# A change to a kernel

A Trainium2 kernel in raw Bass. Each change is traced through the code before it is run; then its result is given, and at the end why.

## The inputs

From the reference program:

~~~python
kernel_name = 'mk_perceiver_d1_seqx_r2_0e7c76'
~~~

The reference program's inputs, by name, type and shape:

~~~text
x: float32 [8, 128, 512]
ctx_1024: float32 [8, 2048, 512]
L0_xattn_wq: float32 [512, 512]
L0_xattn_wk: float32 [512, 512]
L0_xattn_wv: float32 [512, 512]
L0_xattn_wo: float32 [512, 512]
L0_xattn_rel_bias: float32 [32, 16]
L0_attn_ln1_w: float32 [512]
L0_attn_ln2_w: float32 [512]
L0_attn_Wq: float32 [512, 512]
L0_attn_Wk: float32 [512, 512]
L0_attn_Wv: float32 [512, 512]
L0_attn_Wg: float32 [512, 512]
L0_attn_Wo: float32 [512, 512]
L0_attn_gamma: float32 [16]
L0_attn_gn_w: float32 [512]
L0_attn_gn_b: float32 [512]
L0_attn_gate_w: float32 [1408, 512]
L0_attn_up_w: float32 [1408, 512]
L0_attn_down_w: float32 [512, 1408]
L0_ffn_w_router: float32 [512, 8]
L0_ffn_b_router: float32 [8]
L0_ffn_w1: float32 [8, 512, 2048]
L0_ffn_b1: float32 [8, 2048]
L0_ffn_w2: float32 [8, 2048, 512]
L0_ffn_b2: float32 [8, 512]
~~~

## The kernel

This version passes the check below. Parts that the changes do not touch are left out, as marked.

~~~python
from contextlib import ExitStack
import concourse.bass as bass
from concourse import mybir
F32 = mybir.dt.float32
F32R = mybir.dt.float32r
I32 = mybir.dt.int32
U32 = mybir.dt.uint32
ALU = mybir.AluOpType
ACT = mybir.ActivationFunctionType
AX = mybir.AxisListType
P = 128
B, T, D = 8, 128, 512
SRC = 2048
H, DH = 16, 32
DC = D // P
HG = P // DH
G = H // HG
CS = 512
C = SRC // CS
ST = CS // P
# ... lines 21 to 29 left out
RING_BANKS = 5
LAG = C * G
LAST_T = B * C * G
# ... lines 33 to 46 left out
TURN_STEP = LAST_T - HALF
SHIFT0_FREE = LAST_T + G + 1
MOMENT_STEP2 = SHIFT0_FREE + 1
ROOT_STEP2 = MOMENT_STEP2 + HALF - 1
DECAY_STEP = LAST_T + 9
TURN_STEP2 = STEPS - HALF
TURN_AT = {TURN_STEP + b: b for b in range(HALF)} | {TURN_STEP2 + b: HALF + b for b in range(HALF - 1)}
PARTS = (slice(0, HALF), slice(HALF, LAST), slice(LAST, B))
FRONT_MOMENTS = (2 * HALF, 2 * LAST + 2, 2 * B + 4)
FRONT_SCALES = tuple(n + 2 for n in FRONT_MOMENTS)
ITEM_IN = {1: (0, 16), 2: (0, 32), 3: (1, 16), 4: (0, 48), 5: (1, 32), 6: (0, 64)}
ITEMS = (("Wk", 0), ("Wq", 1), ("Wv", 0), ("Wg", 1), ("Wk", 2), ("Wq", 0), ("Wo", 0))
JOBS = ([(0, g, 0) for g in range(G)] + [(1, g, 0) for g in range(G)] + [(2, b, 0) for b in range(HALF)]
        + [(3, g, 0) for g in range(G)] + [(2, b, 1) for b in range(HALF)] + [(4, g, 1) for g in range(G)]
        + [(5, g, 1) for g in range(G)] + [(3, g, 1) for g in range(G)])
TAIL_JOBS = 4 * G
SPLIT_AT = {LAST_T + t0 + c // 2: [(i, c), (i, c + 1)] for i, t0 in ((1, 1), (2, 5), (3, 8)) for c in (0, 2)}
SUM_FROM = LAST * C * G + G
OUT_BANKS = (4, 6, 0, 1, 2, 3, 7, 6)
Z_BANKS = (4, 5, 0, 1)
def main_scores(t):
    return min(t - 1, 2 * (t - FIRST_SCORES))
def of_batches(t, first):
    i = t - first
# ... lines 71 to 76 stand in the diff
    stamp = {at: -1 for at in range(POOL_BANKS)}
    for t in range(STEPS):
        main = t < LAST_T
        ring = range(POOL_BANKS if main else RING_BANKS)
        side = ring if main else (RING_BANKS,)
        turn = [(("st", HG * (t - LAG) + j), ring) for j in range(HG) if 0 <= t - LAG < LAST_T]
# ... lines 83 to 89 stand in the diff
            turn.append((("table", 0), ring))
        if t in TURN_AT and not main:
            turn.append((("h", TURN_AT[t]), ring))
        i = of_batches(t, SHIFT_STEP)
        if i is not None and i < B * G:
            turn.append((("spread", i), side))
        if t == STD_STEP + 1:
            turn += [(("x", b), ring) for b in range(B)]
        if 0 <= t - Q_STEP < B:
            turn.append((("q", t - Q_STEP), ring))
        i = t - WO_STEP
        output = [(("out", i // (C * G)), side)] * (i >= 0 and i % (C * G) == 0 and i // (C * G) < B - 1)
        if not late_values(t):
            turn += output
        for a in list(SCORES_EARLY.get(t, ())) + [main_scores(t)] * (FIRST_SCORES <= t <= LAST_T):
            turn += [(("s", HG * a + j), ring) for j in range(HG)]
        if late_values(t):
            turn += [(("v", t), ring)] + output
        i = of_batches(t, TOTAL_STEP)
        if i is not None and i < (B - 1) * G:
            turn.append((("sum", i), side))
        for n, (key, banks) in enumerate(turn):
            at = min(banks, key=lambda x: stamp[x])
            place[key] = at
# ... lines 114 to 117 left out
POOL_BANKS = 7
# ... lines 119 to 133 left out
def mixer_phase(nc, env):
# ... lines 135 to 137 left out
    with ExitStack() as ctx:
        def sb(name, shape, dt=F32):
            return ctx.enter_context(nc.sbuf_tensor(name, shape, dt))
        def sem(name):
            return ctx.enter_context(nc.semaphore(name))
# ... lines 143 to 145 left out
        wkv_hi, wkv_lo = [w[:].rearrange("p s c n -> p (s c) n") for w in (w_hi, w_lo)]
        ctx_hi, ctx_lo = [h[:].rearrange("p f c b t -> p f c (b t)") for h in (h_hi, h_lo)]
        raw = sb("ctx_raw", [P, 2, CS])
        k = sb("k", [P, C, G, CS])
        v = arena[:, 4096:14336].rearrange("p (c s d) -> p c s d", c=C + 1, s=ST)
        q = sb("q", [P, 3, G, T])
        bias = x_res[:, 0:4].rearrange("p b d -> p (b d)").rearrange("p (u j w) -> p u j w", u=2, j=HG)
        shift0 = x_res[:, 4:8].rearrange("p b d -> p (b d)").rearrange("p (u j s t) -> p u j s t", u=2, j=HG, s=2)
        pT = sb("probT", [P, 2, HG, ST, T])
        shift = z[:, 0:4].rearrange("p b d -> p (b d)").rearrange("p (g j t) -> p g j t", g=G, j=HG)
        total = z[:, 4:8].rearrange("p b d -> p (b d)").rearrange("p (g j t) -> p g j t", g=G, j=HG)
        aT = sb("aT", [P, G, T])
        wo = arena[:, 14336:16384].rearrange("p (g d) -> p g d", g=G)
        x_row = arena[:, 16384:16896]
        ones = sb("att_ones", [P, DH])
        negm = sb("negm", [P, C, H])
        mneg = sb("mneg", [P, H])
        stats = sb("stats", [P, B, 6])
        mv = sb("mv", [P, B, 2])
        std = sb("std", [P, 2, B])
        eps = sb("eps", [P, 2])
        relb = sb("relb", [NB, H])
        ctx_in = [sem(f"ctx_in{i}") for i in range(2)]
        q_in = [sem(f"q_in{i}") for i in range(3)]
        bias_in = [sem(f"bias_in{i}") for i in range(2)]
        shift0_in = [sem(f"shift0_in{i}") for i in range(2)]
# ... lines 172 to 177 stand in the diff
        h_hi_done, h_lo_done, wo_mm, x_in, x_done = (sem("h_hi_done"), sem("h_lo_done"), sem("wo_mm"), sem("x_row_in"),
                                                     sem("x_row_done"))
        table_mm, table_done, table_out = sem("table_mm"), sem("table_done"), sem("table_out")
        copied = sem("copied")
        q_mm, q_done, q_kept = sem("q_mm"), sem("q_done"), sem("q_kept")
        ctx_hi_done, ctx_lo_done = sem("ctx_hi_done"), sem("ctx_lo_done")
        kv_mm, kv_out = sem("kv_mm"), sem("kv_out")
        s_mm, biased, max_done, row_max = sem("s_mm"), sem("biased"), sem("max_done"), sem("row_max")
        shift_mm, shift_out, shift0_done = sem("shift_mm"), sem("shift_out"), sem("shift0_done")
        st_mm, shifted, exp_done = sem("st_mm"), sem("shifted"), sem("exp_done")
        o_mm, o_done = sem("o_mm"), sem("o_done")
        add_step = sem("add_step")
        total_mm, rinv_done = sem("total_mm"), sem("rinv_done")
        x_stored = sem("x_stored")
        res_in = [sem(f"r_res_in{i}") for i in range(2)]
        const_in = sem("r_const_in")
        item_in = [sem(f"r_item_in{i}") for i in range(2)]
        item_hi, item_lo = sem("r_item_hi"), sem("r_item_lo")
        front = sem("r_front")
        decay_step, decay_exp = sem("r_decay_step"), sem("r_decay_exp")
        proj_mm, proj_out, gate_done = sem("r_proj_mm"), sem("r_proj_out"), sem("r_gate_done")
        sc_mm, p_done, y_mm, y_out = sem("r_s_mm"), sem("r_p_done"), sem("r_y_mm"), sem("r_y_out")
        pair_step, norm_mm, norm_step, norm_root = sem("r_pair_step"), sem("r_norm_mm"), sem("r_norm_step"), sem("r_norm_root")
        scaled, gated, y_hi_done = sem("r_scaled"), sem("r_gated"), sem("r_y_hi")
# ... lines 202 to 207 left out
        w_raw = v[:, 1:3].rearrange("p c s d -> p (c s) d")
        ctx0 = normal_q
# ... lines 210 to 218 left out
        def slot(part):
            return part.rearrange("p g s -> p (g s)")
# ... lines 221 to 257 left out
        def cols(f):
            return slice(f * HALF * G, (f + 1) * HALF * G)
        with nc.Block() as block:
            @block.sync
            def _(sp):
                def load_ctx(m):
                    if m >= DC + 2:
                        sp.wait_ge(ctx_lo_done, m - 1)
                    n, i = divmod(m, DC)
                    b, c = divmod(n, C)
                    sp.dma_start(raw[:, m % 2], env["ctxT"][b, :, i, c * CS:(c + 1) * CS]).then_inc(ctx_in[m % 2], 16)
                def keep_q(b):
                    sp.wait_ge(q_done, b + 1)
                    sp.dma_start(env["q_dram"][b], q_home[b]).then_inc(x_stored if b == B - 1 else q_kept, 16)
                def load_q(b):
                    sp.wait_ge(st_mm, (b - 2) * C * H)
                    if b < B - 1:
                        sp.wait_ge(q_kept, 16 * (B - 4))
                    else:
                        sp.wait_ge(x_stored, 16)
                    sp.dma_start(q[:, b % 3], env["q_dram"][b]).then_inc(q_in[b % 3], 16)
                def table_rows(g):
                    return bass.AP(env["table_dram"].tensor, 1 + g * HG * BL, [[1, P], [BL, HG], [1, BW]])
                def load_bias(i):
                    if i >= 2:
                        sp.wait_ge(biased, HG * (i - 1))
                    sp.dma_start(bias[:, i % 2], table_rows(i % G)).then_inc(bias_in[i % 2], 16)
                def load_shift0(i):
                    if i < 2:
                        sp.wait_ge(q_mm, B)
                    else:
                        last = (i - 2) // G * C * G + (i - 2) % G
                        sp.wait_ge(shifted, HG * (last + 1))
                    sp.dma_start(shift0[:, i % 2].rearrange("p j s t -> p j (s t)"), table_rows(i % G)
                                 ).then_inc(shift0_in[i % 2], 16)
                def load_item(i):
# ... lines 294 to 301 stand in the diff
                for i in range(2):
                    half = slice(i * B // 2, (i + 1) * B // 2)
                    sp.dma_start(xs[:, half], env["x"].rearrange("b t d -> t b d")[:, half]).then_inc(xs_in[i], 16)
                sp.dma_start(ident[:], env["ident_in"][:]).then_inc(ident_in, 16)
                sp.dma_start(ln1[:], env["ln1"]).then_inc(ident_in, 16)
                load_ctx(DC)
                load_ctx(DC + 1)
                sp.dma_start(wq, env["wq"].rearrange("(c p) n -> p c n", p=P)).then_inc(wq_in, 16)
                sp.wait_ge(table_done, 2)
                sp.dma_start(env["table_dram"][:], table).then_inc(table_out, 16)
                load_ctx(DC + 2)
                sp.wait_ge(table_out, 16)
                load_bias(0)
                load_bias(1)
                load_ctx(DC + 3)
                sp.dma_start(wo[:], env["wo"].rearrange("(c p) n -> p c n", p=P)).then_inc(wo_in, 16)
                for t in range(STEPS):
                    n, g = divmod(t, G)
                    b, a = divmod(t, C * G)
                    if t >= 2 and t + DC + 2 < B * C * DC:
                        load_ctx(t + DC + 2)
                    if 3 <= t - Q_STEP < B:
                        keep_q(t - Q_STEP)
                    if t == RATE_STEP:
                        sp.wait_ge(turned, B)
# ... lines 327 to 352 left out
                    if t == TURN_STEP:
                        sp.wait_ge(st_mm, (LAST - 1) * C * H)
                        sp.dma_start(first_raw[HALF - 1], env["Wk"].rearrange("(c p) n -> p c n", p=P)[:, HALF - 1]
                                     ).then_inc(rk_in[1], 16)
                    if TURN_STEP < t < TURN_STEP + HALF:
                        c = t - TURN_STEP - 1
                        sp.wait_ge(turned, B + c + 1)
                        sp.dma_start(first_raw[c], env["Wk"].rearrange("(c p) n -> p c n", p=P)[:, c]
                                     ).then_inc(rk_in[c % 2], 16)
                    if t == LAST_T + 1:
                        sp.wait_ge(ctx_lo_done, B * C * DC)
# ... lines 364 to 387 left out
                for n, (i0, i1) in enumerate(PIECES):
                    for j, name in enumerate(("gate", "up")):
                        part = slice(i0 * P, i1 * P)
                        sp.dma_start(gu_raw[:, j, :, part], env[name].rearrange("(c p) n -> p c n", p=P)[:, :, part]
                                     ).then_inc(piece_in[n], 16)
            @block.gpsimd
            def _(pool):
                def low_part(n, i):
                    pool.wait_ge(ctx_hi_done, n * DC + i + 1)
                    pool.tensor_tensor(ctx_lo[:, n % 2, i, :], raw[:, i % 2] if n else ctx0[:, i],
                                       ctx_hi[:, n % 2, i, :].bitcast(F32), ALU.subtract).then_inc(ctx_lo_done, 1)
# ... lines 399 to 404 left out
                def add_up(u):
# ... lines 406 to 414 left out
                    for i, part in enumerate(parts):
                        pool.wait_ge(add_step, adds_done(u) - len(parts) + i)
                        pool.tensor_tensor(total[:, g], total[:, g], part, ALU.add).then_inc(add_step, 1)
# ... lines 418 to 449 left out
                                   ).then_inc(decay_step, 1)
                item_low(4)
                pool.wait_ge(res_in[0], 32)
                pool.wait_ge(item_lo, 5 * DC)
                pool.wait_ge(front, FRONT_SCALES[0])
                for b in range(HALF):
                    base(b)
                item_low(5)
                for b in range(HALF):
                    gate_lo(b)
                item_low(6)
                pool.wait_ge(item_lo, 7 * DC)
                pool.wait_ge(front, FRONT_SCALES[2])
                for b in range(HALF, B):
                    base(b)
                for b in range(HALF, B):
                    gate_lo(b)
                pool.wait_ge(gu_hi_done, 1)
                for j in range(2):
                    sub = pool.tensor_tensor(gu_lo[:, 0, j], gu_raw[:, j, :, 0:P], gu_hi[:, 0, j].bitcast(F32), ALU.subtract)
                sub.then_inc(gu_lo_done, 1)
            @block.scalar
            def _(act):
                def high_part(n, i):
# ... lines 474 to 487 stand in the diff
                        act.wait_ge(q_kept, 16 * (B - 4))
# ... lines 489 to 495 stand in the diff
                def exponent(u):
                    for j in range(0, HG, 2):
                        act.wait_ge(shifted, HG * u + j + 2)
                        act.activation(pT[:, u % 2, j:j + 2], pT[:, u % 2, j:j + 2], ACT.Exp).then_inc(exp_done, 1)
# ... lines 500 to 509 stand in the diff
                    if b:
                        act.wait_ge(shifted, HG * (C * G * b - G + g + 1))
                    act.activation(shift[:, g], home("spread", i)[:].rearrange("p (j t) -> p j t", j=HG), ACT.Copy
                                   ).then_inc(shift_out, 1)
                def rates():
                    act.wait_ge(decay_step, 1)
                    act.activation(rate_tmp[:, 48:64], rate_tmp[:, 32:48], ACT.Exp, scale=-1.0).then_inc(decay_exp, 1)
                    act.wait_ge(decay_exp, 1)
                    act.activation(rate_tmp[:, 64:80], rate_tmp[:, 48:64], ACT.Ln, bias=1.0).then_inc(decay_exp, 1)
                def roots(i):
                    part = PARTS[i]
                    act.wait_ge(front, FRONT_MOMENTS[i])
                    act.activation(r_small[:, 0, part], r_mv[:, part, 1], ACT.Sqrt, bias=r_eps[:, 0:1]).then_inc(std_done, 1)
                    act.activation(r_small[:, 3, part], r_mv[:, part, 1], ACT.Sqrt, bias=r_eps[:, 2:3], scale=1.0 + 1e-6
                                   ).then_inc(std_done, 1)
                def high_h(b):
                    src = home("h", b) if b < LAST else misc
                    if b == 0:
                        act.wait_ge(kv_mm, 2 * TURN_STEP)
                    if b == HALF:
                        act.wait_ge(kv_mm, 2 * LAST_T)
                    act.wait_ge(turned, B + b + 1)
                    for c in range(DC):
                        cp = act.activation(h_of(h_hi, b)[:, c, :], src[:, c * T:(c + 1) * T], ACT.Copy, scale=ln1[:, c:c + 1])
                    cp.then_inc(h_hi_done, 1)
                def item_high(i, c):
                    if c == 0:
                        if i == 0:
                            act.wait_ge(kv_mm, 2 * LAST_T - 1)
                        elif i == 1:
                            act.wait_ge(kv_mm, 2 * LAST_T)
                        else:
                            act.wait_ge(proj_mm, (0, 0, 4, 8, 16, 20, 28)[i])
                    if i == 0:
                        act.wait_ge(rk_in[0], 48)
                        act.wait_ge(rk_in[1], 48)
                    else:
                        act.wait_ge(item_in[ITEM_IN[i][0]], ITEM_IN[i][1])
                    act.activation(item_w[i][0][:, c, :], raw_of(i, c), ACT.Copy).then_inc(item_hi, 1)
                def keep_job(n):
                    item, g, f = JOBS[n]
                    act.wait_ge(proj_mm, n + 1)
                    if n == 0:
                        act.wait_ge(o_mm, C * G * LAST)
                    elif n in (4, 8, 12, 16):
                        act.wait_ge(st_mm, HG * (LAST_T - LAG + n))
                    elif n == 20:
                        act.wait_ge(o_mm, LAST_T)
                    elif n == 28:
                        act.wait_ge(sc_mm, HALF)
                    src = job_bank(n)[:]
                    if item == 2:
                        act.activation(v_ret[f][:, g, :], src, ACT.Copy).then_inc(proj_out, 1)
                    else:
                        dst = (kT, qT, None, gT, kT, qT)[item][f][:, g]
                        act.activation(dst, src.rearrange("p (b t) -> p b t", b=HALF),
                                       ACT.Sigmoid if n >= 28 else ACT.Copy).then_inc(proj_out, 1)
                def keep_y(b):
                    act.wait_ge(y_mm, b + 1)
                    if b == 0:
                        act.wait_ge(wo_mm, B)
                    act.activation(yT[b // HALF][:, :, b % HALF, :], o_bank[:].rearrange("p (g t) -> p g t", g=G), ACT.Copy
                                   ).then_inc(y_out, 1)
# ... lines 573 to 575 left out
                                   ).then_inc(norm_root, 1)
                def gate_hi(b):
                    act.wait_ge(gated, b + 1)
                    if b == 0:
                        act.wait_ge(proj_mm, 24)
                    act.activation(h_of(h_hi, b), yT[b // HALF][:, :, b % HALF, :], ACT.Copy).then_inc(y_hi_done, 1)
                def squares(b):
                    act.wait_ge(o_out, b + 1)
                    act.activation(square[:, b, :], z[:, b, :], ACT.Square, accum_out=z_rms[:, 0, b:b + 1]
                                   ).then_inc(sq_done, 1)
                def z_roots(b0):
                    act.wait_ge(sq_done, b0 + 2)
                    act.activation(z_rms[:, 1, b0:b0 + 2], z_rms[:, 0, b0:b0 + 2], ACT.Sqrt, bias=r_eps[:, 1:2],
                                   scale=1.0 / D).then_inc(std_done, 1)
                def scale_y(b):
                    y = yT[1][:, :, b - HALF, :]
                    for g in range(G):
                        m = b * G + g
                        sc = act.activation(y[:, g, :], y[:, g, :], ACT.Identity, scale=rows[:, 4, m:m + 1],
                                            bias=rows[:, 5, m:m + 1])
                    sc.then_inc(scaled, 1)
                def high_z(b):
                    act.wait_ge(z_turned, b + 1)
                    for c in range(DC):
# ... lines 600 to 609 stand in the diff
                        keep_shift((B - 1) * G + G - 2)
                    if 0 <= t - LAG < LAST_T:
# ... lines 612 to 618 stand in the diff
                    if t == LAST_T - 1:
                        item_high(0, 0)
# ... lines 621 to 627 stand in the diff
                    i = t - SHIFT_STEP
                    if i >= 0 and i % (C * G) < G and i // (C * G) < B and t != LAST_T:
                        keep_shift(i // (C * G) * G + i % (C * G))
                    if t == LAST_T - 1:
                        item_high(0, 2)
                        item_high(0, 3)
                    if 0 <= t - Q_STEP < B:
                        keep_query(t - Q_STEP)
                    if t == STD_STEP:
                        act.wait_ge(moments, 2 * B + 1)
                        act.activation(std[:, 0, :], mv[:, :, 1], ACT.Sqrt, bias=eps[:, 0:1]).then_inc(std_done, 1)
                    if t == RATE_STEP + 2:
                        rates()
                    if t == ROOT_STEP:
                        roots(0)
                    if t == ROOT_STEP2:
                        roots(1)
                    for i, c in SPLIT_AT.get(t, ()):
                        item_high(i, c)
                    if t == DECAY_STEP + 2:
                        act.wait_ge(decay_step, 3)
                        act.activation(decay[:], decay[:], ACT.Exp).then_inc(decay_exp, 1)
                keep_job(16)
                for c in range(DC):
# ... lines 652 to 698 left out
                for j in range(2):
                    cp = act.activation(gu_hi[:, 0, j], gu_raw[:, j, :, 0:P], ACT.Copy)
# ... lines 701 to 705 left out
            def _(dve):
# ... lines 707 to 725 left out
                def maxima(a):
# ... lines 727 to 740 left out
                    if c == C - 1:
                        hs = slice(HG * g, HG * g + HG)
# ... lines 743 to 772 left out
                def scales(i):
                    part = PARTS[i]
                    dve.wait_ge(std_done, 2 * i + 3)
                    dve.reciprocal(r_small[:, 1, part], r_small[:, 0, part]).then_inc(front, 1)
                    dve.reciprocal(r_small[:, 6, part], r_small[:, 3, part]).then_inc(front, 1)
# ... lines 778 to 793 left out
                def low_weights(i):
                    for c in range(i * DC, (i + 1) * DC):
                        dve.wait_ge(w_hi_done, c + 1)
                        dve.tensor_tensor(wkv_lo[:, c, :], w_raw[:, c, :], wkv_hi[:, c, :].bitcast(F32), ALU.subtract
                                          ).then_inc(w_lo_done, 1)
# ... lines 799 to 821 left out
                def spreads(f):
                    part, mean = cols(f), misc[:, 64 * f:64 * f + HALF * G]
                    dve.wait_ge(norm_mm, 2 * f + 1)
                    step(dve.tensor_tensor(rows[:, 0, part], pmv[:, part, 0], mean, ALU.subtract))
                    step(dve.tensor_tensor(rows[:, 1, part], rows[:, 0, part], rows[:, 0, part], ALU.mult))
                    step(dve.tensor_tensor(rows[:, 6, part], rows[:, 1, part], pmv[:, part, 1], ALU.add))
                    assert count[0] == SPREAD[f], count
                def factors(f):
                    part, mean = cols(f), misc[:, 64 * f:64 * f + HALF * G]
                    dve.wait_ge(norm_root, f + 1)
                    step(dve.reciprocal(rows[:, 3, part], rows[:, 2, part]))
                    step(dve.tensor_tensor(by_pair(rows[:, 4, part]), by_pair(rows[:, 3, part]),
                                           gnw.unsqueeze(1).broadcast_to([P, HALF, G]), ALU.mult))
                    step(dve.tensor_tensor(rows[:, 0, part], rows[:, 4, part], mean, ALU.mult))
                    step(dve.tensor_tensor(by_pair(rows[:, 5, part]), gnb.unsqueeze(1).broadcast_to([P, HALF, G]),
                                           by_pair(rows[:, 0, part]), ALU.subtract))
# ... lines 838 to 861 left out
                def low_z(b):
                    dve.wait_ge(zT_hi_done, b + 1)
                    for c in range(DC):
                        part = slice(b * T, (b + 1) * T)
                        lo = dve.scalar_tensor_tensor(out=zT_lo[:, c, part], in0=bank[Z_BANKS[b]][:, c * T:(c + 1) * T],
                                                      scalar=ln2[:, c:c + 1], in1=zT_hi[:, c, part].bitcast(F32),
# ... lines 868 to 899 left out
                for t in range(STEPS):
# ... lines 901 to 909 left out
                    turn = i >= 0 and i % (C * G) == 0 and i // (C * G) < B - 1
                    if turn and not late_values(t):
# ... lines 912 to 916 left out
                    if turn and late_values(t):
# ... lines 918 to 992 left out
                pair_stats(7)
                spreads(1)
                keep(0)
                keep(1)
                factors(1)
                assert count[0] == NORM_STEPS, count
                gate_scaled(4)
                gate_scaled(5)
                keep(2)
                z_scales(0)
                gate_scaled(6)
                keep(3)
                gate_scaled(7)
                keep(4)
                z_scales(2)
                keep(5)
                for b in range(HALF):
                    low_z(b)
            @block.tensor
            def _(pe):
                def wait_for(*key):
                    kind, n = USER[key]
                    if kind == "s":
                        pe.wait_ge(max_done, n + 1)
# ... lines 1017 to 1025 stand in the diff
                        pe.wait_ge(shift_out, n + 1)
                    elif kind == "sum":
                        pe.wait_ge(rinv_done, n + 1)
                    elif kind == "out":
                        pe.wait_ge(x_done, n + 1)
                    elif kind == "q":
                        pe.wait_ge(q_done, n + 1)
                    elif kind == "x":
                        pe.wait_ge(copied, n + 1)
                    elif kind == "table":
                        pe.wait_ge(table_done, 2)
                    elif kind == "job":
                        pe.wait_ge(proj_out, n + 1)
                def project(t, values):
                    n, g = divmod(t, G)
# ... lines 1041 to 1057 stand in the diff
                            mm = pe.matmul(dst[:], lhs, rhs, start=(c == 0 and i == 0), stop=(c == DC - 1 and i == 2))
                    mm.then_inc(kv_mm, 1)
                def scores(a):
                    m, g = divmod(a, G)
                    b = m // C
                    if a % (C * G) == 0:
                        if b < 3:
                            pe.wait_ge(q_done, b + 1)
                        else:
# ... lines 1067 to 1073 stand in the diff
                        pe.matmul(home("s", HG * a + j)[:], q[rng, b % 3, g, :], k[rng, m % C, g, :],
                                  start=True, stop=True).then_inc(s_mm, 1)
                def scores_turned(u):
                    m, g = divmod(u, G)
                    b = m // C
                    for j in range(HG):
                        wait_for("st", HG * u + j)
                    for i in range(ST):
                        for j in range(HG):
                            rng = slice(j * DH, (j + 1) * DH)
                            mm = pe.matmul(home("st", HG * u + j)[:, i * T:(i + 1) * T],
                                           k[rng, m % C, g, i * P:(i + 1) * P], q[rng, b % 3, g, :],
                                           start=True, stop=True)
                            if i == ST - 1:
                                mm.then_inc(st_mm, 1)
                def mix(u):
                    m, g = divmod(u, G)
                    b, c = divmod(m, C)
                    pe.wait_ge(exp_done, 2 * (u + 1))
                    if g == 0:
                        pe.wait_ge(kv_out, 2 * G * (m + 1))
                    if c == 0 and g == 0 and b:
                        pe.wait_ge(o_done, b)
                    for i in range(ST):
# ... lines 1098 to 1175 left out
                def job(n):
# ... lines 1177 to 1182 left out
                    elif n < TAIL_JOBS or n == TAIL_JOBS + 1:
                        pe.wait_ge(proj_out, min(n, TAIL_JOBS))
                    elif n == TAIL_JOBS:
# ... lines 1186 to 1201 left out
                def decay_scores(b):
# ... lines 1203 to 1210 left out
                    for g in range(G):
                        for j in range(HG):
                            rng = slice(j * DH, (j + 1) * DH)
# ... lines 1214 to 1239 left out
                              ).then_inc(norm_mm, 1)
                def turn_z(b):
                    pe.wait_ge(z_scaled, b + 1)
                    for c in range(DC):
                        mm = pe.transpose(bank[Z_BANKS[b]][:, c * T:(c + 1) * T], z_norm[:, b, c * P:(c + 1) * P], ident[:])
                    mm.then_inc(z_turned, 1)
                def gated_output(b):
                    pe.wait_ge(y_lo_done[b // HALF], b % HALF + 1)
                    if b == 0:
                        pe.wait_ge(item_lo, 7 * DC)
                        pe.wait_ge(proj_out, len(JOBS))
                    if OUT_BANKS[b] in OUT_BANKS[:b]:
                        pe.wait_ge(o_out, OUT_BANKS.index(OUT_BANKS[b]) + 1)
                    elif bank[OUT_BANKS[b]] is o_bank:
                        pe.wait_ge(y_out, B)
                    hi, lo = item_w[6]
                    for i, (ys, ws) in enumerate(((h_hi, hi), (h_hi, lo), (h_lo, hi))):
                        for g in range(G):
                            mm = pe.matmul(out_bank(b)[:], h_of(ys, b)[:, g, :], ws[:, g, :],
                                           start=(g == 0 and i == 0), stop=(g == G - 1 and i == 2))
                    mm.then_inc(out_mm, 1)
                for t in range(STEPS):
                    if 0 <= t - LAG < LAST_T:
                        scores_turned(t - LAG)
# ... lines 1264 to 1272 stand in the diff
                        pe.wait_ge(table_in, 32)
                        pe.matmul(home("table", 0)[0:H, 0:BL], relb[:], onehot, start=True, stop=True).then_inc(table_mm, 1)
                    if t in TURN_AT and t > LAST_T:
                        turn_h(TURN_AT[t])
                    i = of_batches(t, SHIFT_STEP)
                    if i is not None and i < B * G:
                        spread(i)
                    if t == STD_STEP + 1:
                        turn_x()
                    if 0 <= t - Q_STEP < B:
                        query(t - Q_STEP)
                    i = t - WO_STEP
                    if t < LAST_T and i >= 0 and i % (C * G) == 0 and not late_values(t):
                        output(i // (C * G))
                    for a in SCORES_EARLY.get(t, ()):
                        scores(a)
                    if FIRST_SCORES <= t <= LAST_T:
                        scores(main_scores(t))
                    if late_values(t):
                        project(t, 1)
                    if t == LAST_T:
                        job(0)
                    for u in mixes(t):
                        if u >= SUM_FROM:
# ... lines 1297 to 1299 left out
                    if late_values(t) and i >= 0 and i % (C * G) == 0:
# ... lines 1301 to 1350 left out
def glu_phase(nc, env):
# ... lines 1352 to 1357 left out
    with ExitStack() as ctx:
        def sb(name, shape, dt=F32):
            return ctx.enter_context(nc.sbuf_tensor(name, shape, dt))
        def sem(name):
            return ctx.enter_context(nc.semaphore(name))
# ... lines 1363 to 1397 left out
        with nc.Block() as block:
# ... lines 1399 to 1426 left out
            def _(act):
                def weights(n):
# ... lines 1429 to 1435 left out
                    for j in range(2):
                        cp = act.activation(gu_hi[:, n % 2, j], raw[:, j, :, i * P:(i + 1) * P], ACT.Copy)
                    cp.then_inc(gu_hi_done, 1)
                def tokens(half):
# ... lines 1440 to 1442 left out
                    for b in range(half * HALF, (half + 1) * HALF):
                        act.wait_ge(turned, b + 1)
                        for c in range(DC):
                            cp = act.activation(hT_hi[:, c, b % HALF * T:(b % HALF + 1) * T],
                                                bank[b % 2][:, c * T:(c + 1) * T], ACT.Copy, scale=ln2[:, c:c + 1])
# ... lines 1448 to 1455 left out
                for half in range(2):
# ... lines 1457 to 1459 left out
                    for i in range(IT):
# ... lines 1461 to 1478 left out
                        if half == 0:
                            act.wait_ge(down_in[i % RING], (i // RING + 1) * 16)
                            act.activation(down_hi[i], down[:, i % RING, :], ACT.Copy).then_inc(down_hi_done, 1)
                        act.wait_ge(prod_done, n + 1)
                        act.activation(aT_hi[:, i, :], prod[:, n % 2, :], ACT.Copy).then_inc(a_hi_done, 1)
# ... lines 1484 to 1486 left out
            def _(dve):
# ... lines 1488 to 1504 left out
                def tokens(b):
                    dve.wait_ge(h_hi_done, b + 1)
                    for c in range(DC):
                        cols = slice(b % HALF * T, (b % HALF + 1) * T)
# ... lines 1509 to 1602 left out
            def _(pe):
                def turn(b):
# ... lines 1605 to 1610 left out
                def narrow(b):
# ... lines 1612 to 1615 left out
                    cols = slice(b % HALF * T, (b % HALF + 1) * T)
# ... lines 1617 to 1655 left out
                for half in range(2):
# ... lines 1657 to 1672 left out
                    if half == 0:
                        turn(HALF)
                        turn(HALF + 1)
                        narrow(0)
                        turn(HALF + 2)
                        turn(HALF + 3)
# ... lines 1679 to 1693 left out
class Route:
    def __init__(self, env):
        arena = env["arena"]
        def part(at, size):
            return arena[:, at:at + size]
        def by_token(at):
            return part(at, B * E).rearrange("p (b e) -> p b e", b=B)
        self.before, self.iota, self.br, self.index, self.starts, self.tiles, lower = [part(at, size)
                                                                                       for _, at, size in ROUTE_INPUTS]
        self.lower = lower.rearrange("p (e f) -> p e f", e=E)
        self.ones = part(4352, P)
        self.spot = part(4608, B * P).rearrange("p (b t) -> p b t", b=B)
        self.logit, self.hit, self.mine, self.pos = [by_token(5632 + i * B * E) for i in range(4)]
        self.top, self.first, self.slot_f, self.count, self.ntile, self.base, self.upto = [part(5888 + i * E, E)
                                                                                           for i in range(7)]
        self.over = part(5952, E * E).rearrange("p (e f) -> p e f", e=E)
        self.past = part(6016, MT * E).rearrange("p (m e) -> p m e", m=MT)
        self.te = part(6144, MT)
        self.upon = part(6160, (B - 1) * E).rearrange("p (b e) -> p b e", b=B - 1)
def choose(dve, step, env, r, b0, b1):
# ... lines 1714 to 1723 left out
    step(dve.tensor_reduce(r.first[:, b0:b1], hit, AX.X, ALU.min))
    step(dve.tensor_tensor(mine, each(r.index), over_e(r.first), ALU.is_equal))
# ... lines 1726 to 1737 left out
def load_w2(sp, env, e, q):
    fours = slice(4 * q, 4 * q + 4)
# ... lines 1740 to 1745 left out
def expert_phase(nc, env):
# ... lines 1747 to 1751 left out
    with ExitStack() as ctx:
        def sb(name, shape, dt=F32):
            return ctx.enter_context(nc.sbuf_tensor(name, shape, dt))
        def sem(name):
            return ctx.enter_context(nc.semaphore(name))
# ... lines 1757 to 1765 left out
        before, iota, starts, tiles, lower = r.before, r.iota, r.starts, r.tiles, r.lower
# ... lines 1767 to 1792 left out
        with nc.Block() as block:
# ... lines 1794 to 1857 left out
            def _(act):
                def tile(k, s, i):
                    for q in range(Q):
# ... lines 1861 to 1863 left out
                        for j in range(4 * q, 4 * q + 4):
                            cp = act.activation(w2_hi[:, j, :], w2[:, j, :], ACT.Copy)
# ... lines 1866 to 1876 left out
                        act.activation(h_hi[:, 4 * q:4 * q + 4, :], h[:, q % 2], ACT.Copy).then_inc(h_hi_done, 1)
# ... lines 1878 to 1883 left out
                for b in range(B):
                    act.wait_ge(back_in[b // (B // 2)], 16 * (B // 2))
                    act.activation(back[:, b, :], back[:, b, :], ACT.Copy, scale=early[:, b:b + 1]).then_inc(masked, 1)
                act.wait_ge(y_done, last * 2 + 2)
                act.activation(y_hi, y[:], ACT.Copy).then_inc(y_hi_done, 1)
            @block.vector
            def _(dve):
# ... lines 1891 to 1938 left out
                def turn(k):
# ... lines 1940 to 1942 left out
                def tile(k):
                    for q in range(Q):
                        fours = slice(4 * q, 4 * q + 4)
# ... lines 1946 to 1960 left out
                turn(0)
                for s in range(2):
                    tile(s)
                    turn(s + 1)
                    finish(s, s, 0)
                last = last_pair(dve)
                with dve.Fori(1, last + 1) as i:
                    for s in range(2):
                        tile(i * 2 + s)
                        turn(i * 2 + s + 1)
# ... lines 1971 to 1982 left out
            def _(pe):
                def turn(k):
# ... lines 1985 to 2011 left out
                def tile(k, s, i):
                    widen(k, s, i)
                    turn(k + 1)
# ... lines 2015 to 2046 left out
def build(nc, ins, out):
    env = dict(ins)
# ... lines 2049 to 2053 left out
    env["ctxT"] = ins["ctxT"].rearrange("b (c p) s -> b p c s", p=P)
# ... lines 2055 to 2109 left out
def kernel(**inputs):
# ... lines 2111 to 2113 left out
    arrays = {
        "x": inputs["x"],
        "ctxT": np.concatenate([inputs["ctx_1024"][:, BW - 1::-1], inputs["ctx_1024"][:, BW:]], axis=1).transpose(0, 2, 1),
        "wq": inputs["L0_xattn_wq"], "wk": inputs["L0_xattn_wk"],
# ... lines 2118 to 2137 left out
~~~

## The check

Each version is built for the chip and then run in the instruction-level simulator with its race detector on. The run must end, and the outputs must be finite and agree with the reference within bounds. A version can fail by a data race, a semaphore race, a deadlock, NaN or inf, wrong values, a read of memory that it has not written, or a refusal by the build. The simulator fills memory that was never written with NaN and refuses most reads of bytes that still belong to an earlier tile. The race detector takes semaphore waits and drains, with what follows from them, as order. Queue order serves between TensorE's matmuls and transposes, except in the row-tile case below; on another engine it does not order a compute instruction's write after an earlier compute instruction's read, whatever the distance. It also counts as data races, when nothing orders them, two engines on one PSUM bank and 32-partition quadrant, reads included; two matmuls from different row tiles of one tiling mode into one bank and quadrant; and two Pool instructions in which different Q7 cores both read or both write the same 16 partitions, the cores being counted from each operand's start partition. A wait on an engine's compute instruction covers its earlier compute instructions. Most reads of SBUF or PSUM bytes last written under another tensor's name are refused, padding included.

## Change 1, to the kernel above

~~~diff
--- before.py
+++ after.py
@@ -71,6 +71,12 @@
     return i // (C * G) * G + i % (C * G) if i >= 0 and i % (C * G) < G else None
 def late_values(t):
     return LAG < t < LAST_T and t % (C * G) in (0, 2, 3, 4)
+def kv_jobs(t):
+    if t < G:
+        return [(2 * t % G + i, t // 2) for i in range(2)]
+    return [(t, 0), (t, 1)]
+def kv_count(t, values):
+    return G * values + t + 1 if t < G else 2 * t + values + 1
 def bank_plan():
     place, user = {}, {}
     last = {at: ("none", 0) for at in range(POOL_BANKS)}
@@ -83,7 +89,7 @@
         if t in TURN_AT and main:
             turn.append((("h", TURN_AT[t]), ring))
         if main:
-            turn += [(("k", t), ring)] + [(("v", t), ring)] * (not late_values(t))
+            turn += [(("kv"[values], n), ring) for n, values in kv_jobs(t) if not values or not late_values(t)]
         elif t - LAST_T < TAIL_JOBS:
             turn.append((("job", t - LAST_T), (RING_BANKS + 1,)))
         if t == 0:
@@ -172,6 +178,7 @@
         wo_in = sem("wo_in")
         wk_in, wv_in, wq_in, ctx0_in, ident_in = sem("wk_in"), sem("wv_in"), sem("wq_in"), sem("ctx0_in"), sem("ident_in")
         rk_in = [wk_in, wv_in]
+        rest_in = sem("rest_in")
         table_in, xs_in = sem("table_in"), [sem(f"xs_in{i}") for i in range(2)]
         w_hi_done, w_lo_done = sem("w_hi_done"), sem("w_lo_done")
         moments, std_done, normed, turned = sem("moments"), env["std_done"], sem("normed"), sem("turned")
@@ -294,8 +301,10 @@
                     sp.dma_start(item_raw[i], env[ITEMS[i][0]].rearrange("(c p) n -> p c n", p=P)).then_inc(item_in[ITEM_IN[i][0]], 16)
                 def load_x(i, part):
                     sp.dma_start(x_res[:, part], env["x_dram"].rearrange("b t d -> t b d")[:, part]).then_inc(res_in[i], 16)
-                sp.dma_start(w_raw[:, 0:DC], env["wk"].rearrange("(c p) n -> p c n", p=P)).then_inc(wk_in, 16)
-                sp.dma_start(ctx0, env["ctxT"][0, :, :, 0:CS]).then_inc(ctx0_in, 16)
+                for i in range(2):
+                    part = slice(2 * i, 2 * i + 2)
+                    sp.dma_start(w_raw[:, part], env["wk"].rearrange("(c p) n -> p c n", p=P)[:, part]).then_inc(rest_in if i else wk_in, 16)
+                    sp.dma_start(ctx0[:, part], env["ctxT"][0, :, part, 0:CS]).then_inc(rest_in if i else ctx0_in, 16)
                 sp.dma_start(relb[:], env["rel_bias"][:]).then_inc(table_in, 16)
                 sp.dma_start(onehot, env["onehot_in"][:]).then_inc(table_in, 16)
                 sp.dma_start(w_raw[:, DC:], env["wv"].rearrange("(c p) n -> p c n", p=P)).then_inc(wv_in, 16)
@@ -474,14 +483,17 @@
                     if n:
                         act.wait_ge(ctx_in[i % 2], 16 * ((n - 1) * DC // 2 + i // 2 + 1))
                     else:
-                        act.wait_ge(ctx0_in, 16)
+                        if i < DC // 2:
+                            act.wait_ge(ctx0_in, 16)
+                        else:
+                            act.wait_ge(rest_in, 32)
                     if n >= 2:
                         act.wait_ge(kv_mm, 2 * G * (n - 1))
                     act.activation(ctx_hi[:, n % 2, i, :], raw[:, i % 2] if n else ctx0[:, i], ACT.Copy
                                    ).then_inc(ctx_hi_done, 1)
                 def keep_k(t):
                     n, g = divmod(t, G)
-                    act.wait_ge(kv_mm, 2 * t + 1)
+                    act.wait_ge(kv_mm, kv_count(t, 0))
                     if n >= C:
                         act.wait_ge(st_mm, HG * (t - LAG + 1))
                     if t == 3 * G:
@@ -489,7 +501,7 @@
                     act.activation(k[:, n % C, g, :], home("k", t)[:], ACT.Copy).then_inc(kv_out, 1)
                 def keep_v(t):
                     n, g = divmod(t, G)
-                    act.wait_ge(kv_mm, 2 * t + 2)
+                    act.wait_ge(kv_mm, kv_count(t, 1))
                     if n > C:
                         act.wait_ge(o_mm, G * (n - C))
                     act.activation(v[:, n % (C + 1), g, :], home("v", t)[:], ACT.Copy).then_inc(kv_out, 1)
@@ -500,10 +512,14 @@
                 def keep_query(b):
                     act.wait_ge(q_mm, b + 1)
                     act.activation(q_home[b], home("q", b)[:].rearrange("p (g t) -> p g t", g=G), ACT.Copy).then_inc(q_done, 1)
-                def high_weights(i):
-                    act.wait_ge(wv_in if i else wk_in, 16)
-                    for c in range(i * DC, (i + 1) * DC):
-                        act.activation(wkv_hi[:, c, :], w_raw[:, c, :], ACT.Copy).then_inc(w_hi_done, 1)
+                def high_weight(c):
+                    if c < DC // 2:
+                        act.wait_ge(wk_in, 16)
+                    elif c < DC:
+                        act.wait_ge(rest_in, 32)
+                    else:
+                        act.wait_ge(wv_in, 16)
+                    act.activation(wkv_hi[:, c, :], w_raw[:, c, :], ACT.Copy).then_inc(w_hi_done, 1)
                 def keep_shift(i):
                     b, g = divmod(i, G)
                     act.wait_ge(shift_mm, i + 1)
@@ -600,10 +616,11 @@
                         cp = act.activation(zT_hi[:, c, b * T:(b + 1) * T], bank[Z_BANKS[b]][:, c * T:(c + 1) * T], ACT.Copy,
                                             scale=ln2[:, c:c + 1])
                     cp.then_inc(zT_hi_done, 1)
-                high_weights(0)
                 for i in range(DC):
+                    high_weight(i)
                     high_part(0, i)
-                high_weights(1)
+                for i in range(DC, 2 * DC):
+                    high_weight(i)
                 for t in range(STEPS):
                     n, g = divmod(t, G)
                     if t == LAST_T:
@@ -612,7 +629,10 @@
                         exponent(t - LAG)
                     if t in TURN_AT and t < LAST_T:
                         high_h(TURN_AT[t])
-                    if t < LAST_T:
+                    if t < G:
+                        for n0, values in kv_jobs(t):
+                            (keep_v if values else keep_k)(n0)
+                    elif t < LAST_T:
                         keep_k(t)
                     elif t - LAST_T < TAIL_JOBS:
                         keep_job(t - LAST_T)
@@ -621,7 +641,7 @@
                         item_high(0, 1)
                     if n < B * C - 1:
                         high_part(n + 1, g)
-                    if t < LAST_T:
+                    if G <= t < LAST_T:
                         keep_v(t)
                     if t in TURN_AT and t > LAST_T:
                         high_h(TURN_AT[t])
@@ -1017,9 +1037,9 @@
                     elif kind == "st":
                         pe.wait_ge(shifted, n + 1)
                     elif kind == "k":
-                        pe.wait_ge(kv_out, 2 * n + 1)
+                        pe.wait_ge(kv_out, kv_count(n, 0))
                     elif kind == "v":
-                        pe.wait_ge(kv_out, 2 * n + 2)
+                        pe.wait_ge(kv_out, kv_count(n, 1))
                     elif kind == "h":
                         pe.wait_ge(h_lo_done, n + 1)
                     elif kind == "spread":
@@ -1041,17 +1061,23 @@
                     key = ("v" if values else "k", t)
                     wait_for(*key)
                     dst = home(*key)
-                    if g == 0 and not values:
+                    first = t == 0 and not values
+                    if g == 0 and not values and not first:
                         pe.wait_ge(ctx_hi_done, (n + 1) * DC)
-                    if t == 0:
-                        pe.wait_ge(w_hi_done, (values + 1) * DC)
+                    if t == 0 and values:
+                        pe.wait_ge(w_hi_done, 2 * DC)
                     w = slice(g * P, (g + 1) * P)
                     for i in range(3):
-                        if t == 0 and i == 1:
-                            pe.wait_ge(w_lo_done, (values + 1) * DC)
-                        if g == 0 and not values and i == 2:
+                        if t == 0 and values and i == 1:
+                            pe.wait_ge(w_lo_done, 2 * DC)
+                        if g == 0 and not values and not first and i == 2:
                             pe.wait_ge(ctx_lo_done, (n + 1) * DC)
                         for c in range(DC):
+                            if first and i == 0:
+                                pe.wait_ge(w_hi_done, c + 1)
+                                pe.wait_ge(ctx_hi_done, c + 1)
+                            elif first:
+                                pe.wait_ge((None, w_lo_done, ctx_lo_done)[i], c + 1)
                             wkv = (wkv_lo if i == 1 else wkv_hi)[:, c + DC * values, :]
                             part = (ctx_lo if i == 2 else ctx_hi)[:, n % 2, c, :]
                             lhs, rhs = (part[:, w], wkv) if values else (wkv[:, w], part)
@@ -1067,7 +1093,7 @@
                             pe.wait_ge(q_in[b % 3], 16 * (b // 3))
                     if a == 0:
                         pe.wait_ge(copied, B)
-                    pe.wait_ge(kv_out, 2 * a + 1)
+                    pe.wait_ge(kv_out, kv_count(a, 0))
                     for j in range(HG):
                         wait_for("s", HG * a + j)
                         rng = slice(j * DH, (j + 1) * DH)
@@ -1264,9 +1290,9 @@
                     if t in TURN_AT and t < LAST_T:
                         turn_h(TURN_AT[t])
                     if t < LAST_T:
-                        project(t, 0)
-                        if not late_values(t):
-                            project(t, 1)
+                        for n, values in kv_jobs(t):
+                            if not values or not late_values(t):
+                                project(n, values)
                     elif 0 < t - LAST_T < TAIL_JOBS:
                         job(t - LAST_T)
                     if t == 0:
~~~

### Trace

1. The hunks in order.
- `kv_jobs` and `kv_count` are new: they set the order and counts of the k and v projections for t < G.
- `bank_plan` takes the k and v keys of a main step from `kv_jobs`.
- Semaphore `rest_in` is new.
- SP splits the wk and ctx0 loads in halves, which touches `w_raw`, `ctx0`, `wk_in`, `ctx0_in` and `rest_in`.
- ACT `high_part` waits by half; `keep_k` and `keep_v` wait on `kv_count`.
- `high_weights` becomes `high_weight(c)`, interleaved with `high_part(0, i)`.
- The ACT main loop keeps banks in `kv_jobs` order for t < G.
- PE `wait_for`, `project`, `scores` and the PE main loop follow the same order and counts.

2. Constants: HG = 128/32 = 4, G = 16/4 = 4, DC = 4, C = 4, LAG = 16, LAST_T = 128. `kv_jobs`: t=0 gives (0,0),(1,0). t=1: 2 % 4 = 2 gives (2,0),(3,0). t=2: 4 % 4 = 0, values 1, gives (0,1),(1,1). t=3 gives (2,1),(3,1). All eight jobs appear once. `kv_count`: k0..k3 are 1..4 and v0..v3 are 5..8, while k4 = 9 and v4 = 10. The last is v127 = 256 = 2*LAST_T. The counts equal the positions in the order of issue.

3. Does ACT raise `kv_out` in that same order? For t < G it runs `for n0, values in kv_jobs(t)`, giving k0,k1 / k2,k3 / v0,v1 / v2,v3. The later `keep_v(t)` is guarded by `G <= t`, so nothing is kept twice. From t=4 it is k then v, as PE issues them up to LAG. For late values PE still issues v after k of the same t, so count 2t+2 holds. ACT uses `n0`, so `n` in `high_part(n + 1, g)` is intact. PE's loop binds a new `n`; `project` is called with it and recomputes its own `n, g`, and the later printed calls use only t, i, a and u.

4. Bank plan: the turn list at t=0 is k0, k1, table; PE issues k0, k1, table. At t=2 it is v0, v1; `late_values` needs t > 16, so nothing is dropped. The string index `"kv"[values]` gives "k" or "v", matching `key = ("v" if values else "k", t)`. At t ≥ 4 the list equals the old one. A later user of k1's bank waits `kv_out >= kv_count(1,0)` = 2, reached when ACT has finished k0 and k1. A later user of v0's bank waits 5. The bookkeeping lines after `place[key] = at` are left out but run by key. Each reuse is ordered across engines.

5. Could the new order cycle? PE k0 needs w_hi, ctx_hi, w_lo and ctx_lo, none of which needs PE. ACT runs `high_weight` 0..3 with `high_part(0, i)`, then 4..7, then keeps. These wait only on DMAs issued by SP before its first wait (`table_done`). v0 needs `w_lo_done >= 8`; before, v0 stood ahead of the table matmul on PE, so DVE must reach `low_weights(1)` without that matmul. Moving v0 later adds no new requirement. ACT at t=0 keeps k0 and k1, then `high_part(1,0)` needs `ctx_in[0] >= 16`, from `load_ctx(4)`, already issued. At t=2 `load_ctx(6)` needs `table_done` (PE t=0) and `ctx_lo_done >= 5`, from `high_part(1,0)` at ACT t=0. No cycle.

6. Split loads. i=0: w_raw 0:2 on `wk_in`, ctx0 0:2 on `ctx0_in`. i=1: both others on `rest_in`, 16+16 = 32. Could a wait pass with only one landed? The two transfers share one semaphore, and the Trainium skill's DMA page warns that a partial value says nothing about which bytes landed. Each reader waits the full 32, so both have landed. Chunks c < 2 wait 16 on a semaphore with one transfer in flight. Shapes agree: `w_raw[:, part]` is [128, 2, 512] against a like slice of wk, and ctx0's half against `[128, 2, 512]` of ctxT.

7. `wk_in` is also `rk_in[0]`, awaited at 48. Its increments are the first half (16) plus first_raw c=0 and c=2 (32), total 48. The second half went to `rest_in`, not `wk_in`, so the total is kept. `rk_in[1]`: wv 16, HALF-1 16, c=1 16 = 48.

8. Pool and DVE readers. Pool reads ctx0[:, i] after `ctx_hi_done >= i+1`; ACT's instruction i waited on the DMA of that half, and that order carries over. DVE reads w_raw[:, c] after `w_hi_done >= c+1`; increments still come in order 0..7. For c ≥ 4, `high_weight` waits `wv_in` 16.

9. PE k0: for i=0, chunk c waits `w_hi_done` and `ctx_hi_done` at c+1; i=1 waits `w_lo_done` c+1; i=2 waits `ctx_lo_done` c+1. After k0 all four are at least 4. k1, k2 and k3 have no waits of their own, but follow on PE and read the same chunks 0..3. v0 waits `w_hi_done` 8, and `w_lo_done` 8 at i=1; v1..v3 follow. At t=4, g == 0 and `first` is false, so `ctx_hi_done >= 8` and `ctx_lo_done >= 8` are kept. The start flag falls on c=0, i=0 only, and no other matmul enters the group.

10. Overwrites. w_raw lies in `v[:, 1:3]`. keep_v(4) writes v[:, 1] after `kv_mm >= 10`, which follows v0 on PE, hence `w_lo_done >= 8`: DVE's reads of w_raw are done. ctx_hi slot 0 is rewritten by `high_part(2, i)` after `kv_mm >= 8`: now k0..k3 and v0..v3, the full set. ctx_lo slot 0 is rewritten after `ctx_hi_done` for n=2, which implies that wait. `mix` reads v at `kv_out >= 2*G*(m+1)` = 8 for m=0: v3 included.

11. `scores(a)` waits `kv_out >= kv_count(a,0)`: a=0 gives 1, a=3 gives 4, a=4 gives 9. k[:, 0, g] is written by then, since the k's come first. Later a equals the old 2a+1.

12. k1 is now written to `k[:, 0, 1]` at `kv_mm >= 2`, before the table matmul instead of after it. Does a startup operand such as `onehot` lie in that slice? `k` is a tensor of its own; the alias lines 202 to 218 are partly left out. Likewise any unseen wait on `kv_mm` or `kv_out` below 8 cannot be traced. Nothing printed shows a conflict. One more semaphore stays within the 256 on the core, of which some are reserved, by the names printed.

13. Weighing: counts, bank releases, partial DMA waits and overwrites all close. The riskiest access is the reading of the second halves of w_raw and ctx0 under the shared `rest_in`, closed by `act.wait_ge(rest_in, 32)`. Next is bank reuse under the new order, closed by `kv_count` in `wait_for`. The forecast is a pass, with a small remainder for aliases in the lines left out.

Verdict before the run: it passes the check (chance of passing: 88 in 100).

### Result

The version passed the check. It also gave the right result on a Trainium2 chip.

## Why change 1 passed

A near version failed with a semaphore race:

~~~text
SemaphoreRace: Activation (I-1988) waits for semaphore $136 wk_in >= 16, which can be met by SP (I-52) (incremented it to 16) and also by SP (I-54) (incremented it to 32): on hardware the wait may pass after either.
~~~

From that version to this one:

~~~diff
--- before.py
+++ after.py
@@ -179,4 +179,5 @@
         wk_in, wv_in, wq_in, ctx0_in, ident_in = sem("wk_in"), sem("wv_in"), sem("wq_in"), sem("ctx0_in"), sem("ident_in")
         rk_in = [wk_in, wv_in]
+        rest_in = sem("rest_in")
         table_in, xs_in = sem("table_in"), [sem(f"xs_in{i}") for i in range(2)]
         w_hi_done, w_lo_done = sem("w_hi_done"), sem("w_lo_done")
@@ -303,6 +304,6 @@
                 for i in range(2):
                     part = slice(2 * i, 2 * i + 2)
-                    sp.dma_start(w_raw[:, part], env["wk"].rearrange("(c p) n -> p c n", p=P)[:, part]).then_inc(wk_in, 16)
-                    sp.dma_start(ctx0[:, part], env["ctxT"][0, :, part, 0:CS]).then_inc(ctx0_in, 16)
+                    sp.dma_start(w_raw[:, part], env["wk"].rearrange("(c p) n -> p c n", p=P)[:, part]).then_inc(rest_in if i else wk_in, 16)
+                    sp.dma_start(ctx0[:, part], env["ctxT"][0, :, part, 0:CS]).then_inc(rest_in if i else ctx0_in, 16)
                 sp.dma_start(relb[:], env["rel_bias"][:]).then_inc(table_in, 16)
                 sp.dma_start(onehot, env["onehot_in"][:]).then_inc(table_in, 16)
@@ -483,5 +484,8 @@
                         act.wait_ge(ctx_in[i % 2], 16 * ((n - 1) * DC // 2 + i // 2 + 1))
                     else:
-                        act.wait_ge(ctx0_in, 16 * (i // 2 + 1))
+                        if i < DC // 2:
+                            act.wait_ge(ctx0_in, 16)
+                        else:
+                            act.wait_ge(rest_in, 32)
                     if n >= 2:
                         act.wait_ge(kv_mm, 2 * G * (n - 1))
@@ -510,6 +514,8 @@
                     act.activation(q_home[b], home("q", b)[:].rearrange("p (g t) -> p g t", g=G), ACT.Copy).then_inc(q_done, 1)
                 def high_weight(c):
-                    if c < DC:
-                        act.wait_ge(wk_in, 16 * (c // 2 + 1))
+                    if c < DC // 2:
+                        act.wait_ge(wk_in, 16)
+                    elif c < DC:
+                        act.wait_ge(rest_in, 32)
                     else:
                         act.wait_ge(wv_in, 16)
@@ -552,5 +558,5 @@
                             act.wait_ge(proj_mm, (0, 0, 4, 8, 16, 20, 28)[i])
                     if i == 0:
-                        act.wait_ge(rk_in[0], 64)
+                        act.wait_ge(rk_in[0], 48)
                         act.wait_ge(rk_in[1], 48)
                     else:
~~~

The easiest place to break was the split load of wk and ctx0: four transfers, and readers that want the first half early. The near version put both wk halves on `wk_in` and let the first chunks wait for 16. The message names the pair: SP (I-52) raises it to 16 and SP (I-54) to 32, and the wait may pass after either.

The rule comes from the message. The Trainium skill's DMA page gives the reason: a DMA's engines finish independently, so increments of two DMAs in flight can together fill a count while part of the first is missing.

Here `.then_inc(rest_in if i else wk_in, 16)` leaves one early transfer on `wk_in`. The later `rk_in[0]` loads stand behind `sp.wait_ge(turned, B + c + 1)`. Both second halves share `rest_in`, but every wait on it is `act.wait_ge(rest_in, 32)`, the full sum, which needs both; Pool and DVE read after ACT's `ctx_hi_done` and `w_hi_done`. `ctx0_in` had the same shape in the near version; likely the same fault, though the message does not name it. The total awaited in `item_high` falls from 64 to 48, because one 16 moved away.

The new order of k and v holds through `kv_count`: k0 to k3 are 1 to 4, v0 to v3 are 5 to 8, and k4 is 9, matching the order in which PE and ACT run `kv_jobs`.

The trace in hindsight. Step 6 decided it: one transfer behind the 16, and the full 32 for the pair on `rest_in`. Steps 2 to 4 closed the reordering and step 7 the total of 48. Steps 4 and 12 leaned on left-out lines: the rest of `bank_plan` and the aliases. The pass settles, for this kernel, the doubt about an unseen alias or an unseen wait on `kv_mm` or `kv_out` below 8 as far as the check sees them; the chip run separately gave the right result. The near version on a chip: not run.

To carry over. When one DMA load is split so that readers can start early, check that no wait for a partial count sits on a semaphore that two transfers in flight both raise; a shared semaphore is sound when each reader waits for the full sum. Recount every later total on that semaphore.
